# A change to a kernel

A Trainium2 kernel in raw Bass. Each change is traced through the code before it is run; then its result is given, and at the end why.

## The inputs

From the reference program:

~~~python
kernel_name = 'mk_gnn_resnorm_d4_gnn_r32_49a471'
~~~

The reference program's inputs, by name, type and shape:

~~~text
x: float32 [3125, 256]
src: int32 [50000]
dst: int32 [50000]
edge_weight: float32 [50000]
L0_gnn_weight: float32 [256, 256]
L0_gnn_bias: float32 [256]
L1_gnn_W: float32 [512, 256]
L1_gnn_b: float32 [256]
L2_gnn_eps: float32 [1]
L2_gnn_W1: float32 [256, 256]
L2_gnn_b1: float32 [256]
L2_gnn_g1: float32 [256]
L2_gnn_be1: float32 [256]
L2_gnn_W2: float32 [256, 256]
L2_gnn_b2: float32 [256]
L2_gnn_g2: float32 [256]
L2_gnn_be2: float32 [256]
L3_gnn_Wp1: float32 [256, 256]
L3_gnn_bp1: float32 [256]
L3_gnn_Wm1: float32 [256, 512]
L3_gnn_bm1: float32 [256]
L3_gnn_Wm2: float32 [256, 512]
L3_gnn_bm2: float32 [256]
L3_gnn_Wm3: float32 [256, 512]
L3_gnn_bm3: float32 [256]
L3_gnn_ln2_g: float32 [256]
L3_gnn_ln2_b: float32 [256]
L3_gnn_ln3_g: float32 [256]
L3_gnn_ln3_b: float32 [256]
~~~

## The kernel

This version passes the check below. Parts that the changes do not touch are left out, as marked.

~~~python
from contextlib import ExitStack
import math
import numpy as np
import concourse.bass as bass
from concourse import mybir
P = 128
ALU = mybir.AluOpType
ACT = mybir.ActivationFunctionType
AX = mybir.AxisListType
F32 = mybir.dt.float32
BF16 = mybir.dt.bfloat16
I32 = mybir.dt.int32
F32R = mybir.dt.float32r
U16 = mybir.dt.uint16
N, E, D = 3125, 50000, 256
FH = D // P
NT = -(-N // P)
NP = NT * P
# ... lines 19 to 26 left out
CH = BLOCKS * CB
EP = CH * P
FAR = 49
BACK = FAR - 1
PADS_PER_NODE = 3
GROUPS0 = [range(0, 5), range(5, 10), range(10, 14), range(14, 18), range(18, 21), range(21, 23), range(23, 24), range(24, NT)]
AROUND = BACK + CB + BACK
QUARTERS = 4
SRC = N // NT
assert SRC * NT == N and SRC < P
# ... lines 37 to 43 stand in the diff
PICK_BITS = 9
NOTHING = float((1 << 24) - 1)
NO_PICK = 1 << PICK_BITS
assert 2 * SRC < 1 << 8
NO_DST = NP + 1
assert (NO_DST + 1) * NPOOL < 1 << 16
LIST0 = CELLS + 1
END_DST = NP
JUNK = NP * NP
A_ROWS = NP + -(-EP // NP)
BIG = float(np.finfo(np.float32).max)
# ... lines 55 to 61 stand in the diff
DBITS = 12
PAD_KEY = float(NP << DBITS)
WIDTH = 392
CHUNKS = 4
CHUNK = 2 * WIDTH
O_SLOTS = 4
C_SLOTS = 3
H_SLOTS = 4
R_SLOTS = 4
HUGE = float(2 ** 120)
LAYERS3 = 3
def build(nc, src_blocks, dst_blocks, w_blocks, src_rows, dst_rows, w_rows, src_flat, dst_flat, x, W0, b0, W1L, b1L, eps, W1, b1, g1, be1,
          W2, b2, g2, be2, Wp, bp, Wm1, bm1, Wm2, bm2, Wm3, bm3, lg2, lb2, lg3, lb3, out):
# ... lines 75 to 77 left out
    S = [nc.dram_tensor(f"running_max_{l}", (CAP + P, D), F32, kind="Internal").ap() for l in range(LAYERS3)]
# ... lines 79 to 83 left out
    with ExitStack() as ctx:
        place = {}
        def sb(name, shape, dt=F32):
            place[name] = -(-nc.sbuf_base // 32) * 32
            return ctx.enter_context(nc.sbuf_tensor(name, shape, dt))
        def sem(name):
            return ctx.enter_context(nc.semaphore(name))
# ... lines 91 to 93 left out
        xT, AT = sb("xT", [P, FH, NP]), sb("AT", [P, FH, NP])
# ... lines 95 to 99 left out
        XW, sums0 = by_node(xT), by_node(AT)
# ... lines 101 to 132 left out
        h_parts = sb("h_parts", [P, H_SLOTS, 3, D], BF16)
        h_rest = sb("h_rest", [P, 2, D])
        w_b = nc.alloc_sbuf_tensor_at("w_b", [P, BLOCKS, CB + BACK], F32, offset=place["h_parts"])
        assert 4 * BLOCKS * (CB + BACK) <= 6 * H_SLOTS * D + 8 * D
        listing = [place["h_parts"]]
        def in_parts(name, shape, dt=F32):
            at = listing[0]
            listing[0] += -(-math.prod(shape[1:]) * (2 if dt == BF16 else 4) // 32) * 32
            assert listing[0] <= place["h_rest"] + 8 * D
            return nc.alloc_sbuf_tensor_at(name, shape, dt, offset=at)
        listF, listI = in_parts("listF", [P, T + 2]), in_parts("listI", [P, T + 2], I32)
        list_src, list_dst = sb("list_src", [P, T], I32), in_parts("list_dst", [P, T + 2])
        seg, last_of = sb("seg", [P, T]), in_parts("last_of", [P, T])
# ... lines 146 to 151 left out
        whole_mask = sb("whole_mask", [P, 1])
        whole_row = sb("whole_row", [P, P])
        col = sb("col", [P, 16])
        fix_row = sb("fix_row", [P, 1], I32)
        end_row = sb("end_row", [P, NT], I32)
        neg_own, neg_other = sb("neg_own", [P, 1]), sb("neg_other", [P, 1])
        h_rows = nc.alloc_sbuf_tensor_at("h_rows", [P, R_SLOTS, D], F32, offset=place["il_idx"])
        assert place["il_idx"] + 4 * R_SLOTS * D <= place["row_b1L"]
        ident_b = sb("ident_b", [P, P], BF16)
        reach, reach_all = sb("reach", [P, 2 * BLOCKS + 1]), sb("reach_all", [P, 2 * BLOCKS + 1])
# ... lines 162 to 167 stand in the diff
        early = [place["XB"]]
        def in_early(name, shape, dt=F32):
            at = early[0]
            early[0] += -(-math.prod(shape[1:]) * (2 if dt == BF16 else 4) // 32) * 32
            assert early[0] <= place["XB"] + 4 * NT * D
            return nc.alloc_sbuf_tensor_at(name, shape, dt, offset=at)
        halfway = [place["AT"] + 4 * NP]
        def in_half(name, shape, dt=F32):
            at = halfway[0]
# ... lines 177 to 185 left out
        same_pool = nc.alloc_sbuf_tensor_at("same_pool", [P, 2, BACK, CH // QUARTERS], BF16, offset=place["xT"])
        assert 2 * BACK * (CH // 2) + 4 * (CELLS // P) <= 4 * FH * NP
        empty = nc.alloc_sbuf_tensor_at("empty", [P, CELLS // P], F32, offset=place["xT"] + 2 * BACK * (CH // 2))
        count, own_no = in_early("count", [P, P]), in_early("own_no", [P, 1])
        pad_keys = in_early("pad_keys", [P, T])
# ... lines 191 to 214 left out
        def weight(name, w):
            here = in_picks if name in ("W0s", "W1Ls", "W1s") else sb
            tile = W2s if name == "W2s" else here(name, [P, w.shape[0] // P, D])
            return tile, w.rearrange("(h p) n -> p h n", p=P)
        weights = [
            weight(n, w) for n, w in (("W0s", W0), ("W1Ls", W1L), ("W1s", W1), ("W2s", W2), ("Wps", Wp),
                                      ("Wm1s", Wm1), ("Wm2s", Wm2), ("Wm3s", Wm3))]
        W0s, W1Ls, W1s, _, Wps, Wm1s, Wm2s, Wm3s = (w[0] for w in weights)
        rows = {}
        for name, v in (("b0", b0), ("b1L", b1L), ("bp", bp), ("bm1", bm1), ("bm2", bm2), ("bm3", bm3),
                        ("lg2", lg2), ("lb2", lb2), ("lg3", lg3), ("lb3", lb3)):
            here = in_picks if name == "b0" else sb
            rows[name] = ({"b1L": b1L_row, "bp": bp_row}.get(name) or here(f"row_{name}", [P, D]), v)
# ... lines 228 to 230 left out
        psum = ctx.enter_context(nc.psum_tensor("bank", [P, 8 * 512], F32))
        bank = [psum[:, 512 * i:512 * (i + 1)] for i in range(8)]
        POOL_COUNTS, RANKS, KEYS = 1, 0, 5
        same = psum[:, 3 * 512:3 * 512 + BACK * CB].rearrange("p (d j) -> p d j", j=CB)
        def row_group(name):
            return rows[name][0][:, :].unsqueeze(1).to_broadcast([P, GT, D])
        edges_in, halo_in = sem("edges_in"), sem("halo_in")
        x_in = sem("x_in")
        weights_in = sem("weights_in")
        zeros_ready, tiles_zero = sem("zeros_ready"), sem("tiles_zero")
        fills_ready, il_zeroed = sem("fills_ready"), sem("il_zeroed")
# ... lines 242 to 245 left out
        counted, own_no_in = sem("counted"), sem("own_no_in")
        ident_ready, quarter_ready, quarter_summed, placed = (
            sem(n) for n in ("ident_ready", "quarter_ready", "quarter_summed", "placed"))
        rests_ready, ranked = sem("rests_ready"), sem("ranked")
        left_ready, left, list_in, list_ready = (sem(n) for n in ("left_ready", "left", "list_in", "list_ready"))
        idx_in, idx_ready, idx_stored = sem("idx_in"), sem("idx_ready"), sem("idx_stored")
        rows_in = [sem(f"rows_in{u}") for u in range(R_SLOTS)]
        ends_made, ends_left, ends_in, ends_ready = (sem(n) for n in ("ends_made", "ends_left", "ends_in", "ends_ready"))
        whole_T, whole_ready = sem("whole_T"), sem("whole_ready")
# ... lines 255 to 261 stand in the diff
        reach_ready, flag_ready = sem("reach_ready"), sem("flag_ready")
        a_in = [sem(f"a_in{j}") for j in range(GT)]
        a_in0 = a_in + [sem(f"a_in{j}") for j in range(GT, SLOTS0)]
        a_used = sem("a_used")
        y_out = sem("y_out")
        t_ready, t_free = sem("t_ready"), sem("t_free")
        z_ready, z_free = sem("z_ready"), sem("z_free")
        tp_ready, tp_free = sem("tp_ready"), sem("tp_free")
        back_ready, back_free = sem("back_ready"), sem("back_free")
        x_ready = sem("x_ready")
        var_ready, sd_ready = sem("var_ready"), sem("sd_ready")
        bn_var, bn_sd_ready, bn_ready = sem("bn_var"), sem("bn_sd_ready"), sem("bn_ready")
        r_ready = sem("r_ready")
        h_ready = sem("h_ready")
        h_stored = [sem(f"h_stored{c}") for c in range(NG)]
        picks_in = [sem(f"picks_in{u}") for u in range(O_SLOTS)]
        picks_out = [sem(f"picks_out{u}") for u in range(O_SLOTS)]
        picks_moved, picks_built = sem("picks_moved"), sem("picks_built")
        high_done, rest_done, mid_done, low_done = (sem(n) for n in ("high_done", "rest_done", "mid_done", "low_done"))
        chunk_ready, chunk_free = sem("chunk_ready"), sem("chunk_free")
# ... lines 282 to 288 stand in the diff
        max_stored = [sem("max_stored0"), sem("max_stored1")]
        fix_read, fix_T, fix_scan, fix_back, fix_ready, fix_written = (
            sem(n) for n in ("fix_read", "fix_T", "fix_scan", "fix_back", "fix_ready", "fix_written"))
        pooled = [sem(f"pooled{j}") for j in range(GT)]
        out_ready, out_stored = sem("out_ready"), sem("out_stored")
        mean_ready, squared, sd_done = ([sem(f"{n}{w}") for w in range(2)] for n in ("mean_ready", "squared", "sd_done"))
        out_scale_ready = sem("out_scale_ready")
        tick = {n: sem(f"tick_{n}") for n in ("sp", "act", "pe", "dve", "pool")}
        def hold(eng, name, s, value):
            eng.wait_ge(s, value)
            eng.sem_inc(tick[name], 1)
        EARLY, LATE = range(2), range(2, GT)
        AHEAD = 2
        N_WEIGHT_LOADS = len(weights) - 1 + len(rows) + len(cols)
# ... lines 303 to 327 left out
        def steps_by(l, i):
            return max(0, min(T, (i + 1 - LAG[l]) * T // STEADY))
# ... lines 330 to 337 left out
        TURNED = {turn_at(t): t for t in range(NT)}
        def slot_of(n):
            return n % NCHUNK % C_SLOTS
        POOL_OF = {t: g for g, ts in enumerate(POOLS) for t in ts}
# ... lines 342 to 354 left out
        def _(sp):
# ... lines 356 to 362 left out
            sp.dma_start(dst_b[:, :, :], dst_blocks.rearrange("p (b e) -> p b e", b=BLOCKS)).then_inc(edges_in, 16)
            sp.dma_start(src_b[:, :, :], src_blocks.rearrange("p (b e) -> p b e", b=BLOCKS)).then_inc(edges_in, 16)
            sp.dma_start(w_b[:, :, :], w_blocks.rearrange("p (b e) -> p b e", b=BLOCKS)).then_inc(edges_in, 16)
            sp.dma_start(eps1[:, :], eps.rearrange("(a b) -> a b", a=1).to_broadcast([P, 1])).then_inc(edges_in, 16)
            sp.wait_ge(zeros_ready, 1)
            sp.dma_start(A_rows[NP:NP + 1, :].rearrange("o (p c) -> (o p) c", p=P), AT[:, 0, 0:NT]).then_inc(a_zeroed[0], 16)
            for t in range(NT):
                if t == AHEAD:
                    full = N // P
# ... lines 372 to 378 stand in the diff
                    for g, cell in enumerate((CELLS, LIST0 + CAP)):
                        sp.dma_start(IL[cell:cell + 1, :], guards[0:1, g:g + 1]).then_inc(il_zeroed, 16)
                    sp.wait_ge(a_zeroed[0], 16 * (AHEAD + 1))
                    sp.sem_inc(tiles_zero, AHEAD)
                if t > AHEAD:
                    sp.wait_ge(a_zeroed[(t - 1) // GT], 16 * ((t - 1) % GT + 1 + (t <= GT)))
                    sp.sem_inc(tiles_zero, 1)
                sp.dma_start(A_rows[t * P:(t + 1) * P, :], AT[:, 0, :]).then_inc(a_zeroed[t // GT], 16)
            for l in range(LAYERS3):
# ... lines 388 to 390 left out
            sp.sem_inc(tiles_zero, 1)
            for tile, view in weights[1:]:
                sp.dma_start(tile[:, :, :], view).then_inc(weights_in, 16)
            for tile, v in rows.values():
# ... lines 395 to 400 left out
            for g, ks in enumerate(GROUPS0):
# ... lines 402 to 462 left out
            for l in range(LAYERS3):
# ... lines 464 to 468 left out
                for i in range(NCHUNK):
# ... lines 470 to 480 left out
                    for k in range(steps_by(l, i - 1) // HALF, steps_by(l, i) // HALF):
                        sp.wait_ge(max_done, RING + l * T + HALF * (k + 1))
# ... lines 483 to 495 left out
        def _(pool):
            pool.memset(ones[:, :], 1.0).then_inc(pool_const, 1)
            pool.memset(AT[:, 0, :], 0.0).then_inc(zeros_ready, 1)
            pool.wait_ge(pool_const, 1)
            pool.affine_select(out=ident[:, :], in_=ones[:, :], compare_op=ALU.is_equal, fill=0.0, base=0,
                               pattern=[[-1, P]], channel_multiplier=1).then_inc(pool_const, 1)
            pool.affine_select(out=upto[:, :], in_=ones[:, :], compare_op=ALU.is_ge, fill=0.0, base=0,
# ... lines 503 to 510 left out
            pool.affine_select(out=before[:, :], in_=ones[:, :], compare_op=ALU.is_gt, fill=0.0, base=0,
                               pattern=[[-1, P]], channel_multiplier=1)
            pool.affine_select(out=row0[:, :], in_=ones[:, :], compare_op=ALU.is_equal, fill=0.0, base=0,
# ... lines 514 to 517 left out
            pool.iota(fix_row[:, :], pattern=[[0, 1]], base=-1, channel_multiplier=T).then_inc(pool_const, 1)
            pool.wait_ge(small_ready, 1)
# ... lines 520 to 527 left out
            def scatter_serially():
# ... lines 529 to 531 left out
                def step(t, b, i):
                    done = [0]
                    def link(ins):
                        done[0] += 1
                        ins.then_inc(slow, 1)
                        hold(pool, "pool", slow, links * t + done[0])
                    def row(of):
                        return of[bass.ds(t * P, P)].rearrange("(a n) -> a n", a=1).to_broadcast([P, P])
                    pool.dma_start(row_i[:, 0, :], row(src_rows)).then_inc(slow_in, 16)
                    pool.dma_start(row_i[:, 1, :], row(dst_rows)).then_inc(slow_in, 16)
                    pool.dma_start(row_w[:, :], row(w_rows)).then_inc(slow_in, 16)
# ... lines 543 to 545 left out
                    link(pool.tensor_scalar(row_key[:, :], row_key[:, :], float(NP), None, ALU.mult))
# ... lines 547 to 549 left out
                    pool.tensor_tensor(row_two[:, 0, :], row_key[:, :], row_w[:, :], ALU.mult)
                    link(pool.tensor_tensor(row_two[:, 1, :], row_key[:, :], before[:, :], ALU.mult))
# ... lines 552 to 558 left out
                    link(pool.tensor_scalar(one[:, 4:5], one[:, 0:1], -1.0, None, ALU.mult))
                    link(pool.tensor_tensor(one[:, 3:4], one[:, 3:4], one[:, 4:5], ALU.add))
                    link(pool.tensor_tensor(one[:, 3:4], one[:, 3:4], one[:, 2:3], ALU.mult))
# ... lines 562 to 568 left out
                    with pool.Fori(0, CB) as i:
                        step(b * CB + i, b, i)
            def leave_edges():
                pool.wait_ge(il_zeroed, 16 * 4)
                pool.wait_ge(left_ready, 1)
                for t in range(CH):
                    pool.indirect_dma_start(out=IL, out_offset=bass.IndirectOffsetOnAxis(ap=il_idx[:, t:t + 1], axis=0),
                                            in_=il_val[:, t:t + 1], in_offset=None).then_inc(left, 16)
                pool.wait_ge(left, 16 * CH)
            def take_list():
                pool.wait_ge(left_ready, 1)
                pool.wait_ge(il_zeroed, 16 * 4)
                pool.dma_start(listF[:, :], bass.AP(tensor=IL.tensor, offset=IL.offset + CELLS, ap=[[T, P], [1, T + 2]])
                               ).then_inc(list_in, 16)
                pool.dma_start(idx_f[:, :, :], IL[0:CELLS, :].rearrange("(g p c) o -> p g (c o)", g=NPOOL, p=P)).then_inc(idx_in, 16)
                pool.wait_ge(idx_ready, 1)
                pool.dma_start(IDX.rearrange("g (p c) -> p g c", p=P), idx_b[:, :, :]).then_inc(idx_stored, 16)
                pool.wait_ge(list_ready, 1)
                pool.wait_ge(ends_made, 1)
                pool.dma_start(ENDT.rearrange("(p c) o -> p (c o)", p=P), ends[:, 1, :]).then_inc(ends_left, 16)
                pool.wait_ge(ends_left, 16)
                pool.dma_start(end_f[:, :], ENDT.rearrange("(t p) o -> p (t o)", p=P),
                               allow_slow_non_contiguous=True).then_inc(ends_in, 16)
            def gather_list(l):
                for c in range(NG):
                    pool.wait_ge(h_stored[c], 16 * (l + FH))
                for t in range(T):
                    u = t % RING
                    pool.wait_ge(max_done, l * T + t + 1)
# ... lines 598 to 619 left out
            def across(row):
                return row.rearrange("o (p n) -> (o p) n", p=P)
            def pool_serially(l):
# ... lines 623 to 630 left out
                with pool.Fori(0, CH) as t:
                    for n, of in enumerate((src_flat, dst_flat)):
# ... lines 633 to 655 left out
            def block_done(b):
                pool.wait_ge(scattered[b % S_TURNS], 16 * CB * (b // S_TURNS + 1))
                pool.sem_inc(blocks_done, 1)
# ... lines 659 to 671 left out
            with pool.Else():
                scatter_serially()
                pool.sem_inc(blocks_done, BLOCKS)
# ... lines 675 to 679 left out
        def _(v):
            chain = [0]
            def link(ins):
                chain[0] += 1
                ins.then_inc(dve, 1)
                v.wait_ge(dve, chain[0])
            v.sem_inc(z_free, 1)
            v.sem_inc(max_done, RING)
            v.sem_inc(back_free, 1)
            v.wait_ge(pool_const, 1)
            v.tensor_tensor_scan(count[:, :], ones[:, :], ones[:, :], 0.0, ALU.mult, ALU.add).then_inc(counted, 1)
            v.wait_ge(halo_in, 32)
            link(v.tensor_scalar(pool_lo[:, :], srcH[:, :], float(BY_TILE), None, ALU.mult))
            v.tensor_scalar(pool_hi[:, :], pool_lo[:, :], TILE_SHIFT + 1, None, ALU.logical_shift_right)
            link(v.tensor_scalar(pool_lo[:, :], pool_lo[:, :], TILE_SHIFT, None, ALU.logical_shift_right))
            link(v.scalar_tensor_tensor(out=pool_of[:, :], in0=pool_lo[:, :], scalar=float(-PAIRS), in1=pool_hi[:, :],
                                        op0=ALU.add, op1=ALU.max))
            link(v.scalar_tensor_tensor(out=pool_key[:, :], in0=dstH[:, 0:BACK + CH], scalar=float(NPOOL), in1=pool_of[:, :],
                                        op0=ALU.mult, op1=ALU.add))
# ... lines 699 to 721 left out
            v.tensor_scalar(reach[:, BLOCKS + 1:], reach[:, BLOCKS + 1:], -1.0, None, ALU.mult)
            link(v.scalar_tensor_tensor(out=key_b[:, :, :], in0=dst_b[:, :, :], scalar=float(NP), in1=src_b[:, :, :], op0=ALU.mult, op1=ALU.add))
# ... lines 724 to 727 left out
            v.tensor_tensor_scan(rests[:, :], ones[:, 0:1].to_broadcast([P, CH]), rest[:, :], 0.0, ALU.mult, ALU.add
# ... lines 729 to 733 left out
            v.tensor_tensor(reach[:, BLOCKS:BLOCKS + 1], col[:, 0:1], col[:, 5:6], ALU.max).then_inc(small_ready, 1)
            v.tensor_copy(col[:, 6:7], bank[RANKS][:, 1:2])
            link(v.tensor_tensor(col[:, 4:5], col[:, 4:5], rests[:, CH - 1:CH], ALU.subtract))
            v.wait_ge(pool_const, 5)
            link(v.tensor_copy(aside[:, :], aside_i[:, :]))
            link(v.tensor_tensor(aside[:, :], aside[:, :], key[:, :], ALU.subtract))
            v.wait_ge(reach_ready, 1)
            link(v.tensor_scalar(reach[0:1, 0:BLOCKS], reach_all[0:1, 0:BLOCKS], 1.0, 1.0, ALU.mult, ALU.add))
            v.tensor_copy(reach_i[:, 0:BLOCKS], reach[0:1, 0:BLOCKS])
            v.tensor_scalar(reach_i[:, BLOCKS:BLOCKS + 1], reach_all[0:1, BLOCKS:BLOCKS + 1], -1.0, 1.0, ALU.mult, ALU.add).then_inc(flag_ready, 1)
            for g, ks in enumerate(GROUPS0):
# ... lines 745 to 753 left out
            def rank(b):
# ... lines 755 to 758 left out
                link(v.tensor_tensor(same, same, window(w_b, b, 1), ALU.mult))
# ... lines 760 to 763 left out
                link(v.tensor_tensor(moved[:, :], later_one[:, :], aside[:, at], ALU.mult))
# ... lines 765 to 769 left out
            v.tensor_scalar(cell, pool, 2.0, None, ALU.mult)
            link(v.tensor_scalar(rests[:, :], rests[:, :], col[:, 4:5], float(LIST0), ALU.add, ALU.add))
            link(v.scalar_tensor_tensor(out=cell, in0=pool, scalar=float(PAIRS), in1=cell, op0=ALU.add, op1=ALU.min))
            v.tensor_scalar(eq[:, :], rests[:, :], float(1 << PICK_BITS), float((1 - LIST0) << PICK_BITS), ALU.mult, ALU.add)
            link(v.scalar_tensor_tensor(out=il_val[:, :], in0=cell, scalar=float(-SRC), in1=src_own, op0=ALU.mult, op1=ALU.add))
            link(v.tensor_tensor(il_val[:, :], il_val[:, :], eq[:, :], ALU.add))
            v.scalar_tensor_tensor(out=line, in0=dst_own, scalar=float(1 << DBITS), in1=src_own, op0=ALU.mult, op1=ALU.add)
            link(v.scalar_tensor_tensor(out=cell, in0=pool, scalar=float(NP), in1=dst_own, op0=ALU.mult, op1=ALU.add))
            v.tensor_tensor(rests[:, :], rests[:, :], cell, ALU.subtract)
            link(v.tensor_tensor(line, line, il_val[:, :], ALU.subtract))
            v.tensor_tensor(rests[:, :], rests[:, :], rest[:, :], ALU.mult)
            link(v.tensor_tensor(line, line, rest[:, :], ALU.mult))
# ... lines 782 to 784 left out
            link(v.tensor_scalar(neg_other[:, :], neg_own[:, :], float(-SRC), float(SRC - NO_PICK), ALU.is_le, ALU.mult))
# ... lines 786 to 791 left out
            def take_list():
# ... lines 793 to 809 left out
                v.tensor_scalar(list_src[:, :], listI[:, 1:T + 1], (1 << DBITS) - 1, None, ALU.bitwise_and)
                link(v.tensor_scalar(list_dst[:, :].bitcast(I32), listI[:, :], DBITS, None, ALU.arith_shift_right))
                link(v.tensor_copy(list_dst[:, :], list_dst[:, :].bitcast(I32)))
                own = list_dst[:, 1:T + 1]
                v.tensor_tensor(seg[:, :], own, list_dst[:, 0:T], ALU.is_equal)
                v.tensor_tensor(whole_mask[:, :], list_dst[:, T:T + 1], list_dst[:, 0:1], ALU.is_equal)
# ... lines 816 to 820 left out
                for m in (seg, carry_mask, whole_mask):
                    last = v.tensor_scalar(m[:, :], m[:, :], 2.0, -1.0, ALU.mult, ALU.add)
                link(last)
                for m in (seg, carry_mask, whole_mask):
                    v.tensor_scalar(m[:, :], m[:, :], BIG, None, ALU.mult)
# ... lines 826 to 829 left out
                def link(self, ins):
                    self.n += 1
                    ins.then_inc(dve, 1)
                    hold(v, "dve", dve, self.value + self.n)
# ... lines 834 to 841 left out
            def evacuate(c, layer):
                hold(v, "dve", a_used, GT + NT * (NG * layer + c + 1))
                for f in (range(FH) if layer == 2 else (1,)):
                    for o in range(2):
                        at = c * GC + o * PIECE
                        y = bank[2 * f + o][:, 0:PIECE]
                        if layer == 2:
                            v.scalar_tensor_tensor(out=HT[:, f, bass.ds(at, PIECE)], in0=xT[:, f, bass.ds(at, PIECE)],
                                                   scalar=eps1[:, 0:1], in1=y, op0=ALU.mult, op1=ALU.add).then_inc(y_out, 1)
                        else:
                            v.tensor_copy(AT[:, f, bass.ds(at, PIECE)], y).then_inc(y_out, 1)
            def split(layer, c, k, js=range(GT)):
                for j in js:
                    hold(v, "dve", hi_ready, ((layer - 1) * NT + NG * c + k) * GT + j + 1)
                    v.tensor_tensor(lo_ring[:, j, :], a_ring[:, j, :], hi_ring[:, j, :].bitcast(F32), ALU.subtract).then_inc(split_ready, 1)
            def low_part(ch, c, layer):
# ... lines 858 to 864 left out
                v.tensor_tensor(lo, x_rows, lo.bitcast(F32), ALU.subtract).then_inc(lo_ready, 1)
            class straight:
                def link(self, ins):
                    link(ins)
# ... lines 869 to 885 left out
            def scale_rows(src, dst):
                for j in range(GT):
                    last = v.tensor_scalar(dst(j), src(j), mv[:, j, 0:1], rstd[:, j:j + 1], ALU.subtract, ALU.mult)
# ... lines 889 to 900 left out
            def take_layer(c, layer, y=tmp):
                take(c, "L1", lambda j: rows["b1L"][0][:, :], lambda j: y[:, j, :])
            def sum_layer(ch, c, layer, y=tmp):
                flat_y = y[:, :, :].rearrange("p t d -> p (t d)")
                ch.link(v.scalar_tensor_tensor(out=flat_y, in0=flat_y, scalar=0.0, in1=tiles(XB, c).rearrange("p t d -> p (t d)"),
                                               op0=ALU.max, op1=ALU.add))
                statistics(ch, lambda j: y[:, j, :])
            def norm_layer(c, layer, y=tmp):
                if layer == 0:
                    scale_rows(tile(sums0, c), tile(XB, c)).then_inc(x_ready, 1)
                else:
# ... lines 912 to 919 stand in the diff
                    if g == len(GROUPS0) - 1:
                        if c:
                            inverses(straight(), ln("L0", c - 1))
                            norm_layer(c - 1, 0)
                        v.wait_ge(y0_out, NG * g + c + 1)
                        statistics(straight(), tile(sums0, c))
                        variances()
            for layer in range(1, 3):
                done = layer - 1
# ... lines 929 to 984 left out
            def batch_norm(n, g, be):
                for c in range(NG):
                    for f in range(FH):
                        for o in range(2):
                            v.wait_ge(t_free, 2 + 4 * (NG * n + c) + 2 * f + o + 1)
                            lo = c * GC + o * PIECE
                            last = v.bn_stats(bn_stat[:, f, 2 * c + o, :], xT[:, f, lo:min(lo + PIECE, N)])
# ... lines 992 to 997 left out
                link(v.tensor_tensor(bn_scale[:, :], bn_scale[:, :], cols[g][0][:, :], ALU.mult))
                link(v.tensor_tensor(bn_ms[:, :], bn_mv[:, :, 0], bn_scale[:, :], ALU.mult))
                v.tensor_tensor(bn_shift[:, :], cols[be][0][:, :], bn_ms[:, :], ALU.subtract).then_inc(bn_ready, 1)
            v.wait_ge(whole_T, 1)
            v.tensor_copy(whole_row[:, :], bank[0][:, 0:P])
            link(v.tensor_tensor(before[:, :], before[:, :], ident[:, :], ALU.add))
            v.scalar_tensor_tensor(out=fix_old[:, 0:P], in0=before[:, :], scalar=NOTHING, in1=bank[0][:, P:2 * P],
                                   op0=ALU.mult, op1=ALU.max).then_inc(whole_ready, 1)
# ... lines 1006 to 1011 left out
            link(v.tensor_tensor(ends[:, 1, :], ends[:, 1, :], ends[:, 0, :], ALU.mult))
# ... lines 1013 to 1044 left out
            def running_max(l, r):
# ... lines 1046 to 1049 left out
                v.wait_ge(max_done, RING + l * T + r)
                v.scalar_tensor_tensor(out=s_ring[:, u, :], in0=s_ring[:, (u - 1) % RING, :], scalar=seg[:, r:r + 1],
                                       in1=g_ring[:, u, :], op0=ALU.min, op1=ALU.max).then_inc(max_done, 1)
            def halves(X):
                return X.rearrange("p (h n) -> p h n", h=FH)
# ... lines 1055 to 1057 left out
            def less_high(l, s):
                n = l * NT + s
                v.wait_ge(high_done, n + 1)
                if n >= 2:
                    v.wait_ge(low_done, n - 1)
                v.tensor_tensor(h_rest[0:ROWS, n % 2, :], h_rows[0:ROWS, n % R_SLOTS, :], h_parts[0:ROWS, n % H_SLOTS, 0, :], ALU.subtract
                                ).then_inc(rest_done, 1)
            def less_mid(l, s):
                n = l * NT + s
                v.wait_ge(rest_done, n + 1)
# ... lines 1068 to 1077 stand in the diff
            for s in POOLS[0]:
                less_mid(0, s)
            for l in range(LAYERS3):
                for i in range(NCHUNK):
                    chunk(l, i)
                    g, at = divmod(i, FH * CHUNKS)
                    first = l and not g
                    if g + 1 < NPOOL:
                        for s in POOLS[g + 1]:
                            if at == (0 if first else 1):
                                if l == 0:
                                    pick(s)
# ... lines 1090 to 1097 stand in the diff
                        v.tensor_tensor(XB[:, g * GT:(g + 1) * GT, :], XB[:, g * GT:(g + 1) * GT, :], row_group("lb3"), ALU.add)
                    if l == 0 and i == ENDS_AT:
                        v.wait_ge(ends_in, 16)
                        v.tensor_copy(end_row[:, :], end_f[:, :]).then_inc(ends_ready, 1)
                    if i == scan_at(l):
                        if l == 0:
                            v.wait_ge(zero_row_in, 16 * LAYERS3)
                        v.wait_ge(fix_T, l + 1)
                        for f in range(FH):
                            last = v.tensor_tensor_scan(RT[:, f, 1:P + 1], whole_row[:, :], bank[6][:, f * P:(f + 1) * P], -BIG,
# ... lines 1108 to 1114 left out
                def merge(t):
                    run = acc[:, :, t * P:(t + 1) * P]
                    v.wait_ge(rt_ready, l * NT + t + 1)
                    both = v.tensor_tensor(run, halves(bank[6 + t % 2][:, 0:D]), run, ALU.max)
                    if l == 2:
                        link(both)
                        both = v.scalar_tensor_tensor(out=run, in0=run, scalar=-1e30, in1=run, op0=ALU.is_gt, op1=ALU.mult)
                    both.then_inc(merged, 1)
                def begin(t):
# ... lines 1124 to 1131 left out
                    if j == GT - 1:
                        v.wait_ge(zp_free, l * NT + t + 1)
                        v.tensor_scalar(less_mean[:, p, 0, :], row_sum[:, p, 0, :], -1.0 / D, None, ALU.mult).then_inc(mean_ready[0], 1)
                def middle(c):
                    g, b = rows[f"lg{l + 1}"][0], rows[f"lb{l + 1}"][0]
# ... lines 1137 to 1140 left out
                    for j in range(GT):
                        last = v.scalar_tensor_tensor(out=y[:, j, :], in0=y[:, j, :], scalar=less_mean[:, p, 0, j:j + 1],
                                                      in1=g[:, :], op0=ALU.add, op1=ALU.mult)
                    link(last)
                    if l == 1:
                        for j in range(GT):
                            last = v.scalar_tensor_tensor(out=XD[:, c * GT + j, :], in0=y[:, j, :], scalar=rstd2[:, p, j:j + 1],
                                                          in1=b[:, :], op0=ALU.mult, op1=ALU.add)
                        last.then_inc(x_done, 1)
                        return
                    for j in range(GT):
                        last = v.scalar_tensor_tensor(out=y[:, j, :], in0=y[:, j, :], scalar=rstd2[:, p, j:j + 1], in1=XB[:, c * GT + j, :],
                                                      op0=ALU.mult, op1=ALU.add, accum_out=row_sum[:, p, 1, j:j + 1])
                    link(last)
                    v.tensor_scalar(less_mean[:, p, 1, :], row_sum[:, p, 1, :], -1.0 / D, None, ALU.mult).then_inc(mean_ready[1], 1)
                def end(c):
# ... lines 1157 to 1162 left out
                    v.tensor_tensor(out_shift[:, p, :], less_mean[:, p, 1, :], out_scale[:, p, :], ALU.mult).then_inc(out_scale_ready, 1)
# ... lines 1164 to 1187 left out
        def _(act):
            act.sem_inc(tp_free, 1)
            act.sem_inc(out_ready, 1)
            act.sem_inc(t_free, 2)
# ... lines 1192 to 1204 left out
            def turn_x(c, r):
                turned(c, r, lambda j: xT[:, :, bass.ds(c * GC + j * P, P)])
# ... lines 1207 to 1229 left out
            def rectify(c):
                for f in range(FH):
                    last = act.activation(HT[:, f, bass.ds(c * GC, GC)], xT[:, f, bass.ds(c * GC, GC)], ACT.Relu,
# ... lines 1233 to 1245 left out
            for layer in range(1, 3):
# ... lines 1247 to 1258 left out
                def group(c, complete):
# ... lines 1260 to 1263 left out
                    if layer == 2 and complete:
                        take_t(c - 2, 0, "b1", xT)
# ... lines 1266 to 1276 left out
            take_t(NG - 2, 0, "b1", xT)
            take_t(NG - 1, 0, "b1", xT)
            bn_deviation(0)
            rectify(0)
            with act.Fori(1, NG) as c:
                rectify(c)
                take_t(c - 1, 1, "b2", xT)
            take_t(NG - 1, 1, "b2", xT)
# ... lines 1285 to 1287 left out
            def prepare(c):
# ... lines 1289 to 1294 left out
                act.sem_inc(h_ready, 1)
# ... lines 1296 to 1302 left out
            def high(l, s):
# ... lines 1304 to 1312 left out
                act.activation(h_parts[0:ROWS, n % H_SLOTS, 0, :], h_rows[0:ROWS, n % R_SLOTS, :], ACT.Copy).then_inc(high_done, 1)
            def mid(l, s):
                n = l * NT + s
                act.wait_ge(rest_done, n + 1)
                act.activation(h_parts[0:ROWS, n % H_SLOTS, 1, :], h_rest[0:ROWS, n % 2, :], ACT.Copy).then_inc(mid_done, 1)
            def parts(l, s):
# ... lines 1319 to 1327 left out
            def turned_tile(l, t):
                act.wait_ge(xt_ready, (l - 1) * NT + t + 1)
                act.activation(xT[:, :, t * P:(t + 1) * P], bank[7][:, 0:D].rearrange("p (h n) -> p h n", h=FH),
                               ACT.Copy).then_inc(xt_free, 1)
# ... lines 1332 to 1348 left out
            for s in POOLS[0]:
                parts(0, s)
            for l in range(LAYERS3):
                if l:
                    for i in range(FH * CHUNKS):
                        first_chunk(l, i)
                        if i in TURNED:
                            turned_tile(l, TURNED[i])
# ... lines 1357 to 1361 left out
                for g in range(1 if l else 0, NPOOL):
                    if g + 1 < NPOOL:
                        for s in POOLS[g + 1]:
                            parts(l, s)
# ... lines 1366 to 1396 left out
        def _(pe):
            pe.sem_inc(a_used, GT)
# ... lines 1399 to 1402 left out
                for d in range(BACK):
                    last = pe.matmul(bank[POOL_COUNTS][:, q * piece:(q + 1) * piece], ident_b[:, :], same_pool[:, q % 2, d, :],
                                     start=d == 0, stop=d == BACK - 1)
                last.then_inc(quarter_summed, 1)
            pe.wait_ge(pool_const, 3)
            pe.wait_ge(rests_ready, 1)
            pe.matmul(bank[RANKS][:, 0:1], upto[:, :], rests[:, CH - 1:CH], start=True, stop=True)
            pe.matmul(bank[RANKS][:, 1:2], ones[:, :], rests[:, CH - 1:CH], start=True, stop=True).then_inc(ranked, 1)
            def turn_x0(t):
# ... lines 1412 to 1424 stand in the diff
                last.then_inc(x_made, 1)
            for t in range(NT):
                turn_x0(t)
                multiply_x0(t)
            def turn_one(src, c, j, r):
                g = NT * r + GT * c + j
                pe.wait_ge(tp_free, g if j else g + 1)
                for f in range(FH):
                    last = pe.transpose(bank[6 + j % 2][:, f * P:(f + 1) * P], src(j, f), ident[:, :])
# ... lines 1434 to 1441 left out
            def aggregate(c, layer):
                pe.wait_ge(y_out, 4 * (NG * layer + c) + y_start)
                for k in range(NG):
# ... lines 1445 to 1447 left out
                    for j in range(GT):
# ... lines 1449 to 1453 left out
                        width = [end - o * PIECE for o, end in enumerate(ends)]
# ... lines 1455 to 1465 left out
            pe.sem_inc(y_out, 1)
            def aggregate0(g, c):
# ... lines 1468 to 1470 left out
                for j in range(GT):
                    out = strip0(g, c)[:, j * D:(j + 1) * D]
                    if g == BIASED:
                        pe.matmul(out, row0[:, :], rows["b0"][0][:, :], start=True, stop=False)
# ... lines 1475 to 1484 left out
            def product(c, stage, terms, j):
                pe.wait_ge(z_free, z_out(stage, c, j))
                for n, (lhs, rhs) in enumerate(terms):
# ... lines 1488 to 1491 left out
            def dense1(c):
                pe.wait_ge(y_out, 4 * (NG * 1 + c) + 4 + y_start)
                pe.wait_ge(tp_free, 1 + NT * TP["L1"] + GT * c + GT)
                for j in range(GT):
                    product(c, "L1", [(nodes(B, c, j, f), W1Ls[:, FH * n + f, :]) for n, B in enumerate((xT, AT)) for f in range(FH)], j)
            def block_product(c, n, w):
                for f in range(FH):
                    for o in range(2):
                        g = 4 * (NG * n + c) + 2 * f + o
                        pe.wait_ge(t_free, g - 1 if n and (c or f) else g + 1)
                        for k in range(FH):
# ... lines 1503 to 1509 stand in the diff
                for c in range(NG):
                    if NG * g + c == 1:
                        pe.wait_ge(placed, BLOCKS)
                    aggregate0(g, c)
            pe.wait_ge(x_ready, 1)
            turn(tile_of(XB, 0), 0, TP["L1"])
            pe.wait_ge(y0_out, NG * len(GROUPS0))
            aggregate(0, 1)
            for c in range(1, NG):
# ... lines 1519 to 1531 left out
                turn(tile_h(c), c, TP["L2"])
                pe.wait_ge(tp_free, 1 + NT * TP["L2"] + GT * c + GT)
                aggregate(c, 2)
                dense2(c - 1)
            dense2(NG - 1)
            pe.wait_ge(list_ready, 1)
            pe.transpose(bank[0][:, 0:P], whole_mask[:, 0:1].to_broadcast([P, P]), ident[:, :])
            pe.transpose(bank[0][:, P:2 * P], from_on[:, 1, 0:1].to_broadcast([P, P]), ident[:, :]).then_inc(whole_T, 1)
            for c in range(NG):
                pe.wait_ge(r_ready, c + 1)
# ... lines 1542 to 1547 stand in the diff
                    for j in range(GT):
                        g = GT * c + j
                        pe.wait_ge(back_free, max(1, g + (1, -3, -3, -3, -2)[j]))
                        for f in range(FH):
                            last = pe.transpose(bank[j % 4][:, f * P:(f + 1) * P], nodes(HT, c, j, f), ident[:, :])
                        last.then_inc(back_ready, 1)
                if c:
                    pe.wait_ge(x_ready, NG * XR["L2"] + c)
                    turn(tile_of(XB, c - 1), c - 1, TP["prep"])
# ... lines 1557 to 1563 stand in the diff
                n = l * NCHUNK + i
                if n:
                    pe.wait_ge(chunk_free, max(n - C_SLOTS + 1, l * NCHUNK))
                if i == 2:
                    pe.wait_ge(*((zp_free, NT * l) if l else (z_free, 1 + NT * (Z["prep"] + 1))))
                out = [bank[2 * slot_of(n) + o][:, 0:WIDTH] for o in range(2)]
                cols = [slice(ch * CHUNK + o * WIDTH, ch * CHUNK + (o + 1) * WIDTH) for o in range(2)]
                for part in range(3):
                    for s in POOLS[g]:
                        m = l * NT + s
                        for o in range(2):
                            last = pe.matmul(out[o], h_parts[0:ROWS, m % H_SLOTS, part, f * P:(f + 1) * P], o_ring[0:ROWS, m % O_SLOTS, cols[o]],
                                             start=part == 0 and s == POOLS[g][0], stop=part == 2 and s == POOLS[g][-1])
                last.then_inc(chunk_ready, 1)
            def turn_tile(l, t):
                u = (l - 1) * NT + t
                if l == 1:
                    pe.wait_ge(zp_free, t + 1)
                else:
                    pe.wait_ge(x_done, t // GT + 1)
                if u:
                    pe.wait_ge(xt_free, u)
# ... lines 1586 to 1600 stand in the diff
                    if at == 0:
                        for s in POOLS[g]:
                            n = l * NT + s
                            if l:
                                pe.wait_ge(picks_in[n % O_SLOTS], 16 * (n // O_SLOTS + 1))
                            else:
# ... lines 1607 to 1614 stand in the diff
                        pe.wait_ge(max_done, RING + T * (l + 1))
                        if l:
                            pe.wait_ge(xt_free, NT * l)
                        for f in range(FH):
                            last = pe.transpose(bank[6][:, f * P:(f + 1) * P], s_ring[:, RING - 1, f * P:(f + 1) * P], ident[:, :])
                        last.then_inc(fix_T, 1)
                    if i == fix_at(l) - 3:
                        pe.wait_ge(fix_scan, l + 1)
                        for f in range(FH):
                            last = pe.transpose(bank[7][:, f * P:(f + 1) * P], RT[:, f, 0:P], ident[:, :])
                        last.then_inc(fix_back, 1)
                def rest_tile(t):
                    pe.wait_ge(pooled[t % GT], 16 * (NG * l + t // GT + 1))
                    pe.wait_ge(fix_ready, l + 1)
                    if l * NT + t >= 2:
                        pe.wait_ge(merged, l * NT + t - 1)
                    for f in range(FH):
                        last = pe.transpose(bank[6 + t % 2][:, f * P:(f + 1) * P], p_ring[:, t % GT, f * P:(f + 1) * P], ident[:, :])
                    last.then_inc(rt_ready, 1)
                def post_product(t):
# ... lines 1635 to 1645 stand in the diff
                    last.then_inc(zp_ready, 1)
                for t in range(NT + 1):
                    if t < NT:
                        rest_tile(t)
                    if t:
                        post_product(t - 1)
def kernel(**inputs):
    import concourse.bacc as _bacc
    from concourse.bass_utils import run_bass_kernel_spmd as _run
    def arr(name):
# ... lines 1656 to 1667 left out
    given = {
# ... lines 1669 to 1674 left out
        "Wp": arr("L3_gnn_Wp1").T, "bp": arr("L3_gnn_bp1"), "Wm1": arr("L3_gnn_Wm1").T, "bm1": arr("L3_gnn_bm1"),
        "Wm2": arr("L3_gnn_Wm2").T, "bm2": arr("L3_gnn_bm2"), "Wm3": arr("L3_gnn_Wm3").T, "bm3": arr("L3_gnn_bm3"),
# ... lines 1677 to 1688 left out
~~~

## The check

Each version is built for the chip and then run in the instruction-level simulator with its race detector on. The run must end, and the outputs must be finite and agree with the reference within bounds. A version can fail by a data race, a semaphore race, a deadlock, NaN or inf, wrong values, a read of memory that it has not written, or a refusal by the build. The simulator fills memory that was never written with NaN and refuses most reads of bytes that still belong to an earlier tile. The race detector takes semaphore waits and drains, with what follows from them, as order. Queue order serves between TensorE's matmuls and transposes, except in the row-tile case below; on another engine it does not order a compute instruction's write after an earlier compute instruction's read, whatever the distance. It also counts as data races, when nothing orders them, two engines on one PSUM bank and 32-partition quadrant, reads included; two matmuls from different row tiles of one tiling mode into one bank and quadrant; and two Pool instructions in which different Q7 cores both read or both write the same 16 partitions, the cores being counted from each operand's start partition. A wait on an engine's compute instruction covers its earlier compute instructions. Most reads of SBUF or PSUM bytes last written under another tensor's name are refused, padding included.

## Change 1, to the kernel above

~~~diff
--- before.py
+++ after.py
@@ -37,7 +37,7 @@
 ROWS = SRC + 1
 BY_TILE, TILE_SHIFT = 4195, 19
 assert all((n * BY_TILE) >> TILE_SHIFT == n // SRC for n in range(N)) and N * BY_TILE < 1 << 24
-PAIRS = 5
+PAIRS = 8
 POOLS = [(2 * i, 2 * i + 1) for i in range(PAIRS)] + [(t,) for t in range(2 * PAIRS, NT)]
 NPOOL = len(POOLS)
 CELLS = NPOOL * NP
@@ -55,7 +55,7 @@
 EPS = 1e-5
 RING = 8
 HALF = RING // 2
-T = 136
+T = 152
 CAP = T * P
 ROUNDS = T // RING
 NONE_ROW = CAP
@@ -162,6 +162,8 @@
         need, need_f = sb("need", [1, len(GROUPS0), BLOCKS]), sb("need_f", [1, len(GROUPS0)])
         need_i = sb("need_i", [1, len(GROUPS0)], I32)
         reach_i = sb("reach_i", [1, BLOCKS + 1], I32)
+        BIASES = ("bp", "bm1", "bm2", "bm3")
+        bias_b, ones_b = sb("bias_b", [P, len(BIASES), D], BF16), sb("ones_b", [P, P], BF16)
         ident, ones = sb("ident", [P, P]), sb("ones", [P, P])
         before = sb("before", [P, P])
         row0 = sb("row0", [P, P])
@@ -255,7 +257,7 @@
         slow_read, slow_max, slow_set = sem("slow_read"), sem("slow_max"), sem("slow_set")
         scattered = [sem(f"scattered{b}") for b in range(S_TURNS)]
         slow_in, slow = sem("slow_in"), sem("slow")
-        small_ready, w0_in = sem("small_ready"), sem("w0_in")
+        small_ready, bias_ready = sem("small_ready"), sem("bias_ready")
         hi_ready, split_ready, lo_ready = sem("hi_ready"), sem("split_ready"), sem("lo_ready")
         blocks_done, need_ready, y0_out = sem("blocks_done"), sem("need_ready"), sem("y0_out")
         x_made, x_kept = sem("x_made"), sem("x_kept")
@@ -282,7 +284,6 @@
         xt_ready, xt_free = sem("xt_ready"), sem("xt_free")
         rt_ready, merged = sem("rt_ready"), sem("merged")
         zp_ready, zp_free = sem("zp_ready"), sem("zp_free")
-        pg_ready, pg_free = sem("pg_ready"), sem("pg_free")
         x_done = sem("x_done")
         gathered = [sem(f"gathered{u}") for u in range(RING)]
         max_done = sem("max_done")
@@ -372,7 +373,7 @@
                     sp.wait_ge(fills_ready, 1)
                     sp.dma_start(XA[:, 0:full, :], x[0:full * P, :].rearrange("(t p) d -> p t d", p=P)).then_inc(x_in, 16)
                     sp.dma_start(XA[0:N - full * P, full, :], x[full * P:N, :]).then_inc(x_in, 16)
-                    sp.dma_start(W0s[:, :, :], weights[0][1]).then_inc(w0_in, 16)
+                    sp.dma_start(W0s[:, :, :], weights[0][1]).then_inc(x_in, 16)
                     sp.wait_ge(fills_ready, 2)
                     sp.dma_start(IL[0:CELLS, :].rearrange("(p c) o -> p (c o)", p=P), empty[:, :]).then_inc(il_zeroed, 16)
                     sp.dma_start(IL[LIST0:LIST0 + CAP, :].rearrange("(p c) o -> p (c o)", p=P), pad_keys[:, :]).then_inc(il_zeroed, 16)
@@ -912,8 +913,20 @@
                     scale_rows(lambda j: y[:, j, :].rearrange("p (h n) -> p h n", h=FH), tile_c(c)).then_inc(x_ready, 1)
                 hold(v, "dve", x_ready, NG * layer + c + 1)
             v.wait_ge(weights_in, 16 * N_WEIGHT_LOADS)
-            v.wait_ge(x_in, 32)
+            v.wait_ge(x_in, 48)
             v.wait_ge(il_zeroed, 16 * 4)
+            link(v.tensor_copy(ones_b[:, :], ones[:, :]))
+            for n, name in enumerate(BIASES):
+                row, left_over = rows[name][0][:, :], h_rest[:, 0, :]
+                one_of, parts = h_parts[:, 0, :, :], bias_b[:, n, :]
+                link(v.tensor_copy(one_of[:, 0, :], row))
+                link(v.tensor_tensor(left_over, row, one_of[:, 0, :], ALU.subtract))
+                link(v.tensor_copy(one_of[:, 1, :], left_over))
+                v.tensor_tensor(one_of[:, 2, :], left_over, one_of[:, 1, :], ALU.subtract)
+                link(v.tensor_scalar(parts, one_of[:, 0, :], ident[:, 0:1], None, ALU.mult))
+                link(v.scalar_tensor_tensor(out=parts, in0=one_of[:, 1, :], scalar=ident[:, 1:2], in1=parts, op0=ALU.mult, op1=ALU.add))
+                link(v.scalar_tensor_tensor(out=parts, in0=one_of[:, 2, :], scalar=ident[:, 2:3], in1=parts, op0=ALU.mult, op1=ALU.add))
+            v.sem_inc(bias_ready, 1)
             for g in range(len(GROUPS0)):
                 for c in range(NG):
                     add_group(g, c)
@@ -1068,10 +1081,6 @@
                 v.wait_ge(mid_done, n + 1)
                 v.tensor_tensor(h_parts[0:ROWS, n % H_SLOTS, 2, :], h_rest[0:ROWS, n % 2, :], h_parts[0:ROWS, n % H_SLOTS, 1, :], ALU.subtract
                                 ).then_inc(low_done, 1)
-            def set_aside(l, t):
-                v.wait_ge(pg_ready, l * NT + t + 1)
-                v.tensor_tensor(xT[:, :, t * P:(t + 1) * P], halves(bank[6][:, 0:D]), halves(rows[f"bm{l + 1}"][0][:, :]), ALU.add
-                                ).then_inc(pg_free, 1)
             for s in POOLS[0]:
                 pick(s)
                 less_high(0, s)
@@ -1090,8 +1099,6 @@
                                 less_high(l, s)
                             if at == (1 if first else 5):
                                 less_mid(l, s)
-                    if i - 3 in TURNED:
-                        set_aside(l, TURNED[i - 3])
                     for r in range(steps_by(l, i - 1), steps_by(l, i)):
                         running_max(l, r)
                     if l == 0 and at == 6 and g < NG:
@@ -1412,13 +1419,11 @@
                 if t:
                     pe.wait_ge(x_kept, 2 * t - 1)
                 else:
-                    pe.wait_ge(x_in, 32)
+                    pe.wait_ge(x_in, 48)
                 for f in range(FH):
                     last = pe.transpose(bank[6][:, f * P:(f + 1) * P], XA[:, t, f * P:(f + 1) * P], ident[:, :])
                 last.then_inc(x_made, 1)
             def multiply_x0(t):
-                if t == 0:
-                    pe.wait_ge(w0_in, 16)
                 pe.wait_ge(x_kept, 2 * t + 1)
                 for f in range(FH):
                     last = pe.matmul(bank[7][:, 0:D], x_turned[:, t % 2, f, :], W0s[:, f, :], start=f == 0, stop=f == FH - 1)
@@ -1503,7 +1508,7 @@
                             last = pe.matmul(t_bank(n, f, o)[:, 0:PIECE], w[:, k, f * P:(f + 1) * P],
                                              HT[:, k, bass.ds(c * GC + o * PIECE, PIECE)], start=k == 0, stop=k == FH - 1)
                         last.then_inc(t_ready, 1)
-            pe.wait_ge(x_in, 32)
+            pe.wait_ge(x_in, 48)
             pe.wait_ge(weights_in, 16 * N_WEIGHT_LOADS)
             pe.wait_ge(pool_const, 4)
             for g in range(len(GROUPS0)):
@@ -1542,6 +1547,7 @@
                 block_product(c, 1, W2s)
             pe.wait_ge(t_free, 2 + 8 * NG)
             pe.wait_ge(whole_ready, 1)
+            pe.wait_ge(bias_ready, 1)
             for c in range(NG + 1):
                 if c < NG:
                     pe.wait_ge(r_ready, NG + c + 1)
@@ -1557,7 +1563,7 @@
                     pe.wait_ge(tp_free, 1 + NT * TP["prep"] + GT * c)
                     for j in range(GT):
                         product(c - 1, "prep", [(nodes(xT, c - 1, j, f), Wps[:, f, :]) for f in range(FH)]
-                                + [(row0[:, :], rows["bp"][0][:, :])], j)
+                                + [(ones_b[:, :], bias_b[:, 0, :])], j)
             def pick_chunk(l, i):
                 g, at = divmod(i, FH * CHUNKS)
                 f, ch = divmod(at, CHUNKS)
@@ -1586,15 +1592,6 @@
                 for f in range(FH):
                     last = pe.transpose(bank[7][:, f * P:(f + 1) * P], XD[:, t, f * P:(f + 1) * P], ident[:, :])
                 last.then_inc(xt_ready, 1)
-            def product_before(l, t, Wm):
-                u = l * NT + t
-                if u:
-                    pe.wait_ge(pg_free, u)
-                if l:
-                    pe.wait_ge(xt_free, u - NT + 1)
-                for f in range(FH):
-                    last = pe.matmul(bank[6][:, 0:D], xT[:, f, t * P:(t + 1) * P], Wm[:, f, :], start=f == 0, stop=f == FH - 1)
-                last.then_inc(pg_ready, 1)
             for l, Wm in enumerate((Wm1s, Wm2s, Wm3s)):
                 for i in range(NCHUNK):
                     g, at = divmod(i, FH * CHUNKS)
@@ -1607,8 +1604,6 @@
                                 pe.wait_ge(picks_built, s + 1)
                             pe.wait_ge(low_done, n + 1)
                     pick_chunk(l, i)
-                    if i - 2 in TURNED:
-                        product_before(l, TURNED[i - 2], Wm)
                     if l and i in TURNED:
                         turn_tile(l, TURNED[i])
                     if i == scan_at(l) - 1:
@@ -1635,11 +1630,14 @@
                     n = l * NT + t
                     out = bank[4 + t % 2][:, 0:D]
                     if t < 2:
-                        pe.wait_ge(pg_free, NT * (l + 1))
+                        if l:
+                            pe.wait_ge(xt_free, NT * l)
                         pe.wait_ge(chunk_free, NCHUNK * (l + 1))
                     else:
                         pe.wait_ge(zp_free, n - 1)
-                    pe.matmul(out.rearrange("p (h n) -> p h n", h=FH), ident[:, :], xT[:, :, t * P:(t + 1) * P], start=True, stop=False)
+                    for f in range(FH):
+                        pe.matmul(out, xT[:, f, t * P:(t + 1) * P], Wm[:, f, :], start=f == 0, stop=False)
+                    pe.matmul(out, ones_b[:, :], bias_b[:, l + 1, :], start=False, stop=False)
                     pe.wait_ge(merged, n + 1)
                     for f in range(FH):
                         last = pe.matmul(out, acc[:, f, t * P:(t + 1) * P], Wm[:, FH + f, :], start=False, stop=f == FH - 1)
~~~

### Trace

**Step 1. The diff, hunk by hunk.**
1. `PAIRS` 5→8: POOLS, `NPOOL`, `CELLS`, NCHUNK and list offsets follow.
2. `T` 136→152: `CAP`, `ROUNDS`, and the tiles `seg`, `list_src`, `listF`, `listI`, `list_dst`, `last_of`, `pad_keys`.
3. New SBUF `bias_b` [P,4,256] bf16 and `ones_b` [P,P] bf16.
4. Semaphore `w0_in` goes, `bias_ready` comes; `pg_ready` and `pg_free` go.
5. The W0s load counts on `x_in`; waits for 32 become 48 (DVE once, PE twice).
6. DVE builds bias parts, with `h_parts[:, 0]` and `h_rest[:, 0]` as scratch.
7. `set_aside` (DVE) and `product_before` (PE, bank 6) go.
8. PE waits for `bias_ready`; the prep bias term is now `ones_b` × `bias_b[:, 0]`.
9. `post_product` multiplies xT by Wm itself, in bank 4 or 5, and adds the bias by matmul.

**Step 2. Pool and list arithmetic.** NT is 25. With 8 pairs and tiles 16 to 24 alone, NPOOL is 17 and CELLS is 17·3200 = 54400, which is 425 per partition. `pool_of` is max(t−8, t//2): t=15 gives max(7,7)=7, t=16 gives max(8,8)=8, t=24 gives 16. `cell` is min(pool+8, 2·pool): pool 8 gives 16, pool 16 gives 24, pool 7 gives 14. These are the first tiles. The assertion (NP+2)·17 = 54434 < 65536 holds. The packed value reaches about (19456+1)·512 ≈ 9.96 million, below 2^24. T=152 divides by 8 and by 4. About 16 edges per node over eight pairs and nine single tiles leave near 18650 edges over for random indices, under CAP 19456. The arithmetic closes.

**Step 3. `x_in` at 48.** The semaphore gets three loads of 16: two of x and one of W0s. Every waiter asks for the full 48, so no partial count can satisfy one. `multiply_x0(0)` lost its `w0_in` wait, but `turn_x0(0)` before it on PE waits for `x_in, 48`. Closed by that line.

**Step 4. xT now stays unmodified until `post_product`.** Does something overwrite it early? In layer l≥1 ACT's `turned_tile` writes xT tile t after `xt_ready`, which PE raises from a transpose issued after all of layer l−1's `post_product` matmuls. A wait on a PE matmul or transpose covers the earlier ones, so the write after read is ordered. The read after write closes with `pe.wait_ge(xt_free, NT * l)` for t<2, covering all 25 tiles. In layer 0 the last writer is ACT's prep turn; the prep wait with c = NG, `tp_free, 1 + NT * TP["prep"] + GT * c`, covers every tile.

**Step 5. PSUM in `post_product`.** Bank 4+t%2: for t<2 `chunk_free, NCHUNK * (l + 1)` frees the chunk slots, and in later layers `zp_free, NT*l` was waited for at chunk 2. For t≥2, `zp_free, n - 1` frees tile n−2. The first matmul has start=True with f=0, then f=1, the bias and two acc matmuls go without it; only this group is open in the bank. The PSUM page's rule of one first flag per open group holds.

**Step 6. Banks 6 and 7 without the pg semaphores.** `fix_T` transposes into bank 6 after `max_done, RING + T * (l + 1)`, a DVE increment that follows the previous layer's merges. `fix_back` into bank 7 follows `xt_free` and `fix_scan`. `rest_tile` 0 and 1 follow `fix_ready` and these. No remaining wait names `pg_ready` or `pg_free`. The schedule functions `scan_at`, `turn_at`, `LAG` and `STEADY` are left out, so their behaviour with 136 chunks is not judged.

**Step 7. The bias values.** Part 0 is the bf16 rounding, part 1 the rounded remainder, part 2 the rest. Columns 0, 1, 2 of `ident` put them on partitions 0, 1, 2, with zero elsewhere. A lhsT of ones sums the three on every output row. Both operands are bf16 in SBUF with fp32 output in PSUM, which is legal. The rows were loaded before `weights_in`. Unlinked `one_of[:, 2, :]` is followed by a linked DVE instruction whose wait covers it before it is read. The values close.

**Step 8. Who else owns the scratch bytes?** `h_parts` is a tile of 4·3·256·2 = 6144 bytes per partition. But `w_b` is placed with `offset=place["h_parts"]`, and `listing = [place["h_parts"]]` starts `listF` at the same byte. With T=152, `listF` takes 616 bytes (0 to 615, padded to 640), `listI` 640 to 1255, and `list_dst` starts at 1280. The new `one_of = h_parts[:, 0, :, :]` writes bytes 0 to 1535, over all of `listF`.

The `w_b` half: its printed read is in `rank`, on DVE, in the linked line `link(v.tensor_tensor(same, same, window(w_b, b, 1), ALU.mult))`. That wait puts it before the bias writes if the ranks come first.

**Step 9. The `listF` half, followed.** Pool's `take_list` is printed: `pool.wait_ge(left_ready, 1)`, `pool.wait_ge(il_zeroed, 16 * 4)`, then `pool.dma_start(listF[:, :], ...).then_inc(list_in, 16)`. `left_ready` speaks for DVE's il_val and il_idx, which are finished ahead of the layer code. The bias build stands after it in the DVE stream, behind waits for `weights_in`, `x_in` and `il_zeroed`, all raised by loads and stores of SP. None is raised by the list DMA, and DVE does not wait for `list_in` in the printed lines before the build.

In the other direction: does Pool wait for the build before the DMA? `bias_ready` is waited for only by PE. `leave_edges` waits for its own `left` count. So the write of `listF` by DMA and DVE's writes and reads of `h_parts[:, 0]` have no printed order.

**Step 10. Could DVE's `take_list` come before the build?** It consumes `listF` into `listI`, `seg` and `list_dst`. The code between the end of its definition and `v.wait_ge(weights_in, ...)` is partly left out, but what is printed there is definitions, and the `list_ready` wait on PE stands after `dense2(NG - 1)`. `list_dst` and `last_of` also share this region. Pool's call site is left out as well; an extra wait there cannot be excluded. The old use of `h_parts` came far later, after `whole_ready`, behind the list.

**Step 11. Two outcomes of the overlap.** If the DMA lands after the build, it overwrites finished scratch: a write after write and a write after read that nothing orders. If it lands before, the build destroys `listF`, and the later conversion reads bytes last written as `h_parts`. With CH ≈ 391 indirect DMAs in front of the list load, the first is likelier. `h_rest[:, 0]` begins at 6144 and is reached by the list tiles only if the unseen ones are large.

**Step 12. Space.** `bias_b` and `ones_b` add 2304 bytes, the T tiles little, while tiles by NPOOL shrink. The total cannot be formed.

**Step 13. Weighing.** The matmul rewrite, xT lifetime and counts hold. The scratch in `h_parts` overlaps `listF` while Pool's list load is free to run, and no printed wait orders the two. The forecast is a data race, with a refused read next, and a pass only if an unseen wait holds the list load back.

Verdict before the run: it fails with a data race (chance of passing: 30 in 100).

### Result

The version failed with a data race.

~~~text
RaceCondition: Single-core race (core 0)
WRITE(listF_67) without proper synchronization with prior op READ(h_parts) which is DVE instruction #317, but this WRITE is only synchronized with DVE instructions through #289. The current op is SDMA packets on SWDGE queue 0 (qPoolDynamic) engines 0,1,2,3,4,5,6,7,8,9,10,11,12,13,14,15 (#784 on engine 0).
Prior Instruction I-26247 : DVE TensorScalarPtr out=[dt.bfloat16@bias_b_set+768:[[1024, 128], [1, 256]]] in=[dt.bfloat16@h_parts_set:[[3072, 128], [1, 256]], dt.float32@ident_set:[[128, 128], [1, 1]]] op0=AluOpType.mult reverse0=False op1=AluOpType.bypass reverse1=False apply_transpose=False is_tensor_scalar_addr=False is_scalar_tensor_tensor=False is_tensor_tensor_scan=False negate_second_output=False  update:S[dve]++1
Current Instruction I-4347 :  PL DMACopy wait:S[il_zeroed]>=64 out=[dt.float32@listF_67_set:[[154, 128], [1, 154]]] in=[dt.float32@places_and_list_set+54400:[[152, 128], [1, 154]]] queue=qPoolDynamic mode=Copy oob_is_err=True cce_op=AluOpType.bypass single_packet=False ant_dge_precooked=False  update:S[list_in]+=16
~~~

## Trying a fix

Step 9 found this. DVE instruction #317 reads `h_parts` into the fourth quarter of `bias_b`; Pool's `list_in` DMA writes `listF_67` with DVE covered only through #289. The list load needs a wait for the finished build, and `bias_ready` already signals that.

~~~diff
--- before.py
+++ after.py
@@ -580,4 +580,5 @@
                 pool.wait_ge(left_ready, 1)
                 pool.wait_ge(il_zeroed, 16 * 4)
+                pool.wait_ge(bias_ready, 1)
                 pool.dma_start(listF[:, :], bass.AP(tensor=IL.tensor, offset=IL.offset + CELLS, ap=[[T, P], [1, T + 2]])
                                ).then_inc(list_in, 16)
~~~

The increment of `bias_ready` follows a linked DVE instruction, so the wait covers every scratch access before `listF` is written. The build waits for SP's loads only, and in the failed run it had reached its last bias without this DMA, so a deadlock is unlikely. The semaphore rises once, and PE's wait is unaffected. The remaining risks are a second fault in the left-out schedule for 136 chunks, or wrong values from the longer list. Chance of passing: 77 in 100.

The patched version passed the check.

The run confirms that waiting for `bias_ready` ends the race without a deadlock in the simulator; the version was not run on a chip. The forecast's "SP's loads only" is false: `v.wait_ge(il_zeroed, 16 * 4)` also waits for SP's stores. The patch cures the fault and keeps the whole change. It gives up only the overlap of the list load, and the Pool work behind it, with the bias build.

## Why change 1 failed

The deciding rule is the check's: a DMA's write and another engine's accesses to the same bytes count as ordered only through semaphore waits and drains, with what follows from them. The Trainium skill's architecture page calls unsynced concurrent access to the same memory a real hazard, so a chip could get a wrong bias or a spoilt list (not run).

Before the change the list load had no bias build beside it. `h_parts` was written by the later part-splitting code, likely after the list was consumed; part of that code is left out.

The trace in hindsight. The forecast was right, and by the right cause. Steps 8 and 9 decided it.

One point of step 10 is loose: `last_of` starts at byte 1920, past the scratch's last byte 1535. It lies inside `h_parts`, but of the two tiles named there only `list_dst`, from byte 1280, is touched by the build's writes to it.

Step 10 left Pool's call site open; the message shows no hidden wait there that reaches the bias build. Step 11's likelier order fits the message, in which the DMA comes after the read of part 0 of the last bias; its "CH ≈ 391" rested on a left-out definition. The `w_b` order in step 8 leaned on unseen lines, as did the schedules in step 6 and the space in step 12; the patched version, which keeps them all, settles these for the check only.

To carry over. When a change borrows an existing tile as early scratch, list every name placed on that tile's bytes. Check that each access under another name that conflicts with the scratch's writes or reads is ordered before or after them, and that neither side overwrites a value still needed.
